# A change to a kernel

A Trainium2 kernel in raw Bass. Each change is traced through the code before it is run; then its result is given, and at the end why.

## The inputs

From the reference program:

~~~python
kernel_name = 'mk_recurrent_d2_jaxref_r4_5d000d'
~~~

The reference program's inputs, by name, type and shape:

~~~text
L0_attn_x: float32 [16, 1024, 256]
L0_attn_Wq: float32 [256, 256]
L0_attn_Wk: float32 [256, 256]
L0_attn_Wv: float32 [256, 256]
L0_attn_Wg: float32 [256, 256]
L0_attn_Wgk1: float32 [256, 16]
L0_attn_Wgk2: float32 [16, 256]
L0_attn_bgk2: float32 [256]
L0_attn_gamma: float32 [256]
L0_attn_beta: float32 [256]
L0_attn_Wout: float32 [256, 256]
L0_ffn_w_gate: float32 [256, 8]
L0_ffn_w_noise: float32 [256, 8]
L0_ffn_Wd: float32 [8, 256, 64]
L0_ffn_bd: float32 [8, 64]
L0_ffn_Wu: float32 [8, 64, 256]
L0_ffn_bu: float32 [8, 256]
L1_attn_Wq: float32 [256, 256]
L1_attn_bq: float32 [256]
L1_attn_Wk: float32 [256, 32]
L1_attn_bk: float32 [32]
L1_attn_Wv: float32 [256, 32]
L1_attn_bv: float32 [32]
L1_attn_Wo: float32 [256, 256]
L1_attn_bo: float32 [256]
L1_ffn_fast_b: float32 [16, 16]
L1_ffn_w_fc: float32 [1024, 256]
L1_ffn_w_proj: float32 [256, 1024]
L1_ffn_u: float32 [1024, 16]
L1_ffn_v: float32 [16, 256]
L1_ffn_gate: float32 []
~~~

## The kernel

This version passes the check below. Parts that the changes do not touch are left out, as marked.

~~~python
from contextlib import ExitStack
import numpy as np
import concourse.bass as bass
from concourse import mybir
F32 = mybir.dt.float32
F32R = mybir.dt.float32r
BF16 = mybir.dt.bfloat16
U32 = mybir.dt.uint32
ALU = mybir.AluOpType
ACT = mybir.ActivationFunctionType
AX = mybir.AxisListType
P = 128
D = 256
KD = D // P
S = 1024
NC = S // P
NG = S // 512
H = 16
DH = D // H
HH = H // 2
E = 8
BN = 64
EB = E * BN
RANK = 16
QB = 64
WIN = 64
HALF = WIN // 2
KW = 192
HID = 1024
MT = HID // P
EPS = 1e-5
BIG = -1e30
DV = DH + 1
def build_program(nc, a, out, n_seq):
    ctx = ExitStack()
    ctx.enter_context(nc.allow_non_contiguous_dma(reason="small transposed weights"))
    def sb(name, shape, dt=F32):
        return ctx.enter_context(nc.sbuf_tensor(name, shape, dt))
    def sem(name):
        return ctx.enter_context(nc.semaphore(name))
# ... lines 41 to 49 left out
    minus_same = sb("minus_same", [P, QB], BF16)
# ... lines 51 to 67 left out
    SH = S + 2 * HALF
# ... lines 69 to 143 left out
    xl = sb("xl", [P, NG, KD, 512], F32R)
    gk_hi = xh[:].rearrange("p g k t -> p (g k t)").rearrange("p (c d) -> p c d", d=D)
    gk_lo = xl[:].rearrange("p g k t -> p (g k t)").rearrange("p (c d) -> p c d", d=D)
    q2 = qt
    x_next = qt[:].rearrange("p k t -> p (k t)").rearrange("p (c d) -> p c d", d=D)
    am_flat = am[:].rearrange("p h t -> p (h t)")
    k2_bf = am_flat[:, 0:SH].bitcast(BF16).rearrange("p (g k) -> p g k", g=2)
    v2 = sb("v2", [P, 2 * NC, 2, DV])
    qx_bf = decay_state[:].rearrange("p b a d -> p (b a d)").bitcast(BF16).rearrange("p (h t) -> p h t", t=P)
    row_max = sb("row_max", [P, 2, H])
    shift = sb("shift", [P, 2, 2, H, QB], BF16)
    pr = xn[:, 0:4, :].rearrange("p c d -> p (c d)").rearrange("p (b h q) -> p b h q", b=2, q=QB)
    rden = sb("rden", [P, H])
    o2 = am_flat[:, SH:SH + D]
    o2t = am_flat[:, SH + D:SH + 2 * D]
    t_hi = hb[:].bitcast(F32R)
    t_st = sb("t_st", [P, NG, 512], F32R)
    qx_flat = qx[:].rearrange("p b h t -> p (b h t)")
    relu = qx_flat[:, 0:3 * 512].rearrange("p (b t) -> p b t", b=3)
    sq = qx_flat[:, 3 * 512:6 * 512].rearrange("p (b t) -> p b t", b=3)
    sq_hi = sb("sq_hi", [P, 3, 512], F32R)
    sq_lo = sb("sq_lo", [P, 3, 512], F32R)
    ft = kt[:, :, 0:512]
    z, zact, gk = am_flat.rearrange("p (c d) -> p c d", d=D), xn, attn2
    gk1_t, gk2, v_nat = (am_flat[0:RANK, i * D:(i + 1) * D] for i in range(3))
# ... lines 169 to 173 left out
    bank = [ctx.enter_context(nc.psum_tensor(f"bank{i}", [P, 512], F32)) for i in range(8)]
# ... lines 175 to 206 left out
        (u_nat[:], a["L1_ffn_u"].rearrange("(m p) r -> p m r", p=P)),
    ]
    for h in range(HH):
        loads.append((b_k2[h * DH:(h + 1) * DH, :], a["L1_attn_bk"].rearrange("(g d) -> d g", g=2)))
    for k in range(KD):
        loads.append((w_down[:, k, :].rearrange("p (e b) -> p e b", e=E),
                      a["L0_ffn_Wd"][:, k * P:(k + 1) * P, :].rearrange("e p b -> p e b")))
    names = ("xc_ok xtp_ok xt_ok zp_ok z_ok zabs_ok zexp_ok zln_ok gk_ok "
             "top_ok gsel gexp_ok gates_ok gtp_ok gt_ok qkp_ok qk_ok vg_ok kp_ok hp_ok hb_ok tg_ok sg_ok hg_ok ktok_ok "
             "qx_ok at_ok am_ok cum_ok din_ok dout_ok dst_ok vt_ok smid_ok end_ok ds_ok ssum_ok state_ok ot_ok "
             "ots_ok otok_ok o1_ok ost_ok ove_ok ors_ok onorm_ok ogam_ok obet_ok y_ok ytp_ok yt_ok s_ok hgtp_ok "
             "hgt_ok f_ok tf_ok f1_ok f2_ok x_ok "
             "st2 ve2 rs2 xn2_ok xt2p_ok xt2_ok qk2p_ok qk2_ok kbf_ok v2p_ok v2_ok qx2_ok qxb_ok sc_ok max_ok dmax_ok "
             "stp_ok pr_ok pv_ok rden_ok o2_ok o2tp_ok o2t_ok s2p_ok s2_ok xh_ok xl_ok tp_ok thi_ok tst_ok h2p_ok "
             "relu_ok sq_ok sqh_ok sql_ok pj_ok ft_ok ftp_ok tf2_ok f3_ok f4_ok y2_ok gkh_ok gkl_ok nst_ok nve_ok nrs_ok "
             "nxn_ok").split()
    s = {n: sem(n) for n in names}
    turn_banks = (0, 3, 0, 3, 0, 3, 0, 7)
    qk_banks = (1, 2, 4, 1, 5, 6, 5, 6)
    x_in = [sem(f"x_in{c}") for c in range(NC)]
    out_done = sem("out_done")
    first, last = s[names[0]].num, x_in[-1].num
    head_banks = {"before": ((4, 5, 6, 7, 4, 5, 6, 7), (0, 1, 2, 3, 0, 1, 2, 3)),
                  "body": ((0, 0, 0, 0, 0, 0, 0, 0), (0, 0, 0, 0, 1, 2, 3, 1))}
    def head_load(sp, index):
        for c in range(NC):
            sp.dma_start(x_next[:, c, :], x_dram[bass.ds(index * NC + c, 1), :, :].rearrange("o p d -> (o p) d"))\
              .then_inc(x_in[c], 16)
    def head_stats(dve, c):
        dve.wait_ge(x_in[c], 16)
        nc.vector.bn_stats(stats[:, c, :], x_next[:, c, :]).then_inc(s["nst_ok"], 1)
    def head_moments(dve):
        dve.wait_ge(s["nst_ok"], NC)
        for c in range(NC):
            nc.vector.bn_aggr(moments[:, c, :], stats[:, c, :]).then_inc(s["nst_ok"], 1)
    def head_rstd(pool):
        pool.wait_ge(s["nst_ok"], 2 * NC)
        nc.gpsimd.tensor_scalar(veps[:], moments[:, :, 1], EPS, None, ALU.add).then_inc(s["nve_ok"], 1)
        pool.wait_ge(s["nve_ok"], 1)
        nc.gpsimd.tensor_tensor(rstd[:], veps[:], minus_half[:], ALU.pow).then_inc(s["nrs_ok"], 1)
    def head_normalise(dve, c):
        if c == 0:
            dve.wait_ge(s["nrs_ok"], 1)
        nc.vector.tensor_scalar(xn[:, c, :], x_next[:, c, :], moments[:, c, 0:1], rstd[:, c:c + 1],
                                ALU.subtract, ALU.mult).then_inc(s["nxn_ok"], 1)
    def head_turn(pe, c, where="body"):
        turned = bank[head_banks[where][0][c]]
# ... lines 254 to 264 left out
    def head_turned(act, c, where="body"):
        turned = bank[head_banks[where][0][c]]
        act.wait_ge(s["xtp_ok"], c + 1)
        nc.scalar.copy(xt[:, :, c * P:(c + 1) * P], turned[:, 0:D].rearrange("p (k t) -> p k t", k=KD))\
          .then_inc(s["xt_ok"], 1)
    def head_project(pe, c, where="body"):
        out = bank[head_banks[where][1][c]]
        pe.wait_ge(s["xt_ok"], c + 1)
        if where == "before" and c >= 4:
            pe.wait_ge(s["z_ok"], 2 * (c - 3))
        elif c == 7:
            pe.wait_ge(s["z_ok"], 10)
        for cols in (slice(0, D), slice(D, D + E)):
            for k in range(KD):
                mm = nc.tensor.matmul(out[:, cols], xt[:, k, c * P:(c + 1) * P], w_z[:, k, cols],
                                      start=(k == 0), stop=(k == KD - 1))
        mm.then_inc(s["zp_ok"], 1)
    def head_logits(dve, c, where="body"):
        out = bank[head_banks[where][1][c]]
        dve.wait_ge(s["zp_ok"], c + 1)
        nc.vector.tensor_tensor(z[:, c, :], out[:, 0:D], bc_gk[:], ALU.add).then_inc(s["z_ok"], 1)
        nc.vector.tensor_copy(logits[:, c, :], out[:, D:D + E]).then_inc(s["z_ok"], 1)
# ... lines 287 to 290 left out
            def link(ins):
                done[0] += 1
                ins.then_inc(cst, 1)
                pool.wait_ge(cst, done[0])
            def band(tile, width):
                link(nc.gpsimd.affine_select(out=tile, in_=tile, compare_op=ALU.is_ge, fill=BIG, base=0,
                                             pattern=[[1, width]], channel_multiplier=-1))
                link(nc.gpsimd.affine_select(out=tile, in_=tile, compare_op=ALU.is_ge, fill=BIG, base=WIN - 1,
                                             pattern=[[-1, width]], channel_multiplier=1))
# ... lines 300 to 337 left out
            def link(ins):
                done[0] += 1
                ins.then_inc(tern, 1)
                dve.wait_ge(tern, done[0])
# ... lines 342 to 377 left out
        def _(pe):
            pe.wait_ge(w_sem, 16 * len(loads))
            for k in range(KD):
                mm = nc.tensor.matmul(bank[k][:, 0:D], gk1_t[:, k * P:(k + 1) * P], gk2[:], start=True, stop=True)
            mm.then_inc(prep_done, 1)
            for k in range(KD):
                mm = nc.tensor.matmul(bank[2 + k][:, 0:RANK], v_nat[:, k * P:(k + 1) * P], fb_t[:], start=True,
                                      stop=True)
            mm.then_inc(prep_done, 1)
        @block.sync
        def _(sp):
            for dst, src in nat_loads:
                sp.dma_start(dst, src).then_inc(nat_sem, 16)
            sp.wait_ge(prep, 1)
            for r in range(4):
                sp.dma_start(b_nat[32 * r:32 * r + E, :], a["L0_ffn_bu"]).then_inc(b_sem, 16)
            for dst, src in loads:
                sp.dma_start(dst, src).then_inc(w_sem, 16)
            head_load(sp, 0)
            sp.wait_ge(w_sem, 16 * len(loads))
# ... lines 398 to 402 left out
            def turn(parts):
                nonlocal n
                if n >= 4:
                    pe.wait_ge(tern_act, n - 3)
                for j, part in enumerate(parts):
                    mm = nc.tensor.transpose(bank[2 + n % 4][:, j * P:(j + 1) * P], part, ident[:])
                mm.then_inc(tern_pe, 1)
                n += 1
# ... lines 411 to 418 left out
        def _(act):
            for b in range(2):
                rest = slice(QB * (1 - b), QB * (2 - b))
                for parity in range(2):
                    nc.scalar.copy(shift[rest, parity, b, :, :],
                                   same_q[rest, :].unsqueeze(1).broadcast_to([QB, H, QB]))
            targets = [fc_t[:, k, m * P:(m + 4) * P] for k in range(KD) for m in range(0, MT, 4)]
            targets += [pj_t[:, m:m + 2, :].rearrange("p m d -> p (m d)") for m in range(0, MT, 2)]
            targets += [u_t[:, m * P:(m + 4) * P] for m in range(0, MT, 4)]
            for n, target in enumerate(targets):
                act.wait_ge(tern_pe, n + 1)
                nc.scalar.copy(target, bank[2 + n % 4][:]).then_inc(tern_act, 1)
        @block.gpsimd
        def _(pool):
            pool.wait_ge(tern_act, 10)
            nc.gpsimd.memset(gates[:], 0.0).then_inc(tern_clear, 1)
            head_rstd(pool)
        @block.vector
        def _(dve):
            for c in range(NC):
                head_stats(dve, c)
            head_moments(dve)
    with nc.Block() as block:
        @block.vector
        def _(dve):
            for c in range(NC):
                head_normalise(dve, c)
            for c in range(NC):
                head_logits(dve, c, "before")
        @block.gpsimd
        def _(pool):
            nc.gpsimd.memset(attn2[:, 0, 0:1], 0.0).then_inc(out_done, 1)
        @block.tensor
        def _(pe):
            for c in range(NC + 1):
                if c < NC:
                    head_turn(pe, c, "before")
                if c:
                    head_project(pe, c - 1, "before")
        @block.scalar
        def _(act):
            for c in range(NC):
                head_turned(act, c, "before")
    nc.all_engine_barrier(sems_to_clear=range(first, last + 1))
    with nc.Fori(0, n_seq) as seq:
        with nc.Block() as block:
            @block.sync
            def _(sp):
                sp.wait_ge(out_done, seq * (16 * NC) + 1)
                for c in range(NC):
                    sp.dma_start(x[:, c, :], x_dram[bass.ds(seq * NC + c, 1), :, :].rearrange("o p d -> (o p) d"))\
                      .then_inc(s["xc_ok"], 16)
                sp.wait_ge(s["qx2_ok"], 2 * NC)
                head_load(sp, (seq + 1) % n_seq)
                for c in range(NC):
                    sp.wait_ge(s["y2_ok"], c + 1)
                    sp.dma_start(out_dram[bass.ds(seq * NC + c, 1), :, :].rearrange("o p d -> (o p) d"),
                                 x[:, c, :]).then_inc(out_done, 16)
            @block.gpsimd
            def _(pool):
                def head_queries(src, c, done):
                    for half in range(2):
                        nc.gpsimd.tensor_tensor(
                            qx[:, c % 2, half * HH:(half + 1) * HH, :],
                            src[:, half:half + 1, c * P:(c + 1) * P].broadcast_to([P, HH, P]),
                            head_mask[:].unsqueeze(2).broadcast_to([P, HH, P]), ALU.mult).then_inc(s[done], 1)
                def norm_affine(c):
                    pool.wait_ge(s["ost_ok"], 2 * c + 2)
                    nc.gpsimd.tensor_scalar(o_veps[:], o_mom[:, 1:2], EPS, None, ALU.add).then_inc(s["ove_ok"], 1)
                    pool.wait_ge(s["ove_ok"], c + 1)
                    if c:
                        pool.wait_ge(s["onorm_ok"], c)
                    nc.gpsimd.tensor_tensor(o_rstd[:], o_veps[:], minus_half[:, 0:1], ALU.pow)\
                      .then_inc(s["ors_ok"], 1)
                    pool.wait_ge(s["onorm_ok"], c + 1)
                    nc.gpsimd.tensor_tensor(o_gam[:], o_norm[:], bc_gamma[:], ALU.mult).then_inc(s["ogam_ok"], 1)
                    pool.wait_ge(s["ogam_ok"], c + 1)
                    if c:
                        pool.wait_ge(s["y_ok"], c)
                    nc.gpsimd.tensor_tensor(o_bet[:], o_gam[:], bc_beta[:], ALU.add).then_inc(s["obet_ok"], 1)
                def decay_low(i):
                    pool.wait_ge(s["gkh_ok"], i + 1)
                    nc.gpsimd.tensor_tensor(gk_lo[:, 2 * i:2 * i + 2, :], gk[:, 2 * i:2 * i + 2, :],
                                            gk_hi[:, 2 * i:2 * i + 2, :].bitcast(F32), ALU.subtract)\
                      .then_inc(s["gkl_ok"], 1)
                def rstd2(part, lo, hi):
                    pool.wait_ge(s["st2"], 2 * hi)
                    nc.gpsimd.tensor_scalar(veps[:, lo:hi], moments[:, lo:hi, 1], EPS, None, ALU.add)\
                      .then_inc(s["ve2"], 1)
                    pool.wait_ge(s["ve2"], part + 1)
                    nc.gpsimd.tensor_tensor(rstd[:, lo:hi], veps[:, lo:hi], minus_half[:, lo:hi], ALU.pow)\
                      .then_inc(s["rs2"], 1)
                pool.wait_ge(s["qk_ok"], 2)
                head_queries(qt, 0, "qx_ok")
                for i in range(NC // 2):
                    decay_low(i)
                for c in range(NC):
# ... lines 516 to 519 left out
                    if c + 1 < NC:
                        pool.wait_ge(s["dst_ok"], c + 1)
                        if c:
                            pool.wait_ge(s["state_ok"], c)
                        nc.gpsimd.tensor_tensor(
                            end_mask[:], decay_state[:, c % 2, 1, :].rearrange("p (h f) -> p h f", h=2),
                            head_block[:].unsqueeze(1).broadcast_to([P, 2, P]), ALU.mult).then_inc(s["end_ok"], 1)
                        if c + 1 == 4:
                            pool.wait_ge(s["qk_ok"], 6)
                        if c:
                            pool.wait_ge(s["at_ok"], 4 * c)
                        head_queries(qt, c + 1, "qx_ok")
                rstd2(1, NC - 2, NC - 1)
                norm_affine(NC - 1)
                rstd2(2, NC - 1, NC)
                pool.wait_ge(s["qk2_ok"], 2)
                head_queries(q2, 0, "qx2_ok")
                for c in range(1, NC):
                    if c == 4:
                        pool.wait_ge(s["qk2_ok"], 6)
                    if c >= 2:
                        pool.wait_ge(s["stp_ok"], 4 * (c - 1))
                    head_queries(q2, c, "qx2_ok")
                    if c in (3, 5):
                        g = c // 4
                        pool.wait_ge(s["xh_ok"], g + 1)
                        nc.gpsimd.tensor_tensor(xl[:, g], xt[:, :, g * 512:(g + 1) * 512], xh[:, g].bitcast(F32),
                                                ALU.subtract).then_inc(s["xl_ok"], 1)
                for n in range(NG * MT):
                    pool.wait_ge(s["relu_ok"], n + 1)
                    if n >= 3:
                        pool.wait_ge(s["sql_ok"], n - 2)
                    nc.gpsimd.tensor_tensor(sq[:, n % 3, :], relu[:, n % 3, :], relu[:, n % 3, :], ALU.mult)\
                      .then_inc(s["sq_ok"], 1)
                    if n == 5:
                        head_rstd(pool)
            @block.scalar
            def _(act):
                def pair(t, i):
                    return t[:, 2 * i:2 * i + 2, :]
                def first_queries_keys(n):
                    g, which, half = n // 4, n // 2 % 2, n % 2
                    act.wait_ge(s["qkp_ok"], n + 1)
                    nc.scalar.copy((kt if which else qt)[:, half, g * 512:(g + 1) * 512], bank[4 + n % 4][:])\
                      .then_inc(s["qk_ok"], 1)
# ... lines 565 to 598 left out
                def output_turned(c):
                    act.wait_ge(s["ytp_ok"], c + 1)
                    if c:
                        act.wait_ge(s["s_ok"], c)
                    nc.scalar.copy(yt[:], bank[7][:, 0:D].rearrange("p (k t) -> p k t", k=KD))\
                      .then_inc(s["yt_ok"], 1)
# ... lines 605 to 633 left out
                def chunk_turned(c):
                    act.wait_ge(s["xt2p_ok"], c + 1)
                    nc.scalar.copy(xt[:, :, c * P:(c + 1) * P],
                                   bank[turn_banks[c]][:, 0:D].rearrange("p (k t) -> p k t", k=KD))\
                      .then_inc(s["xt2_ok"], 1)
                def queries_keys(n):
                    g, which, half = n // 4, n // 2 % 2, n % 2
                    act.wait_ge(s["qk2p_ok"], n + 1)
                    dst, bias = (kt, b_k2) if which else (q2, b_q2)
                    nc.scalar.activation(dst[:, half, g * 512:(g + 1) * 512], bank[qk_banks[n]][:],
                                         ACT.Identity, bias=bias[:, half:half + 1]).then_inc(s["qk2_ok"], 1)
                for c in range(NC - 1):
                    chunk_turned(c)
# ... lines 647 to 651 left out
                def attention_turned(c):
                    act.wait_ge(s["o2tp_ok"], c + 1)
                    if c:
                        act.wait_ge(s["s2p_ok"], c)
                    nc.scalar.copy(o2t, bank[0][:, 0:D])\
                      .then_inc(s["o2t_ok"], 1)
                def queries_bf(c, half):
                    act.wait_ge(s["qx2_ok"], 2 * c + half + 1)
                    if c:
                        act.wait_ge(s["sc_ok"], 8 * c)
                    nc.scalar.copy(qx_bf[:, half * HH:(half + 1) * HH, :],
                                   qx[:, c % 2, half * HH:(half + 1) * HH, :]).then_inc(s["qxb_ok"], 1)
                queries_bf(0, 0)
                queries_bf(0, 1)
                for n in range(4, 8):
                    queries_keys(n)
                for c in range(NC):
                    for u in range(4):
                        n = 4 * c + u
                        act.wait_ge(s["stp_ok"], n + 1)
                        if n >= 2:
                            act.wait_ge(s["pv_ok"], n - 1)
# ... lines 674 to 680 left out
                def squares(n):
                    act.wait_ge(s["sq_ok"], n + 1)
                    if n >= 3:
                        act.wait_ge(s["pj_ok"], n - 2)
                    nc.scalar.copy(sq_hi[:, n % 3, :], sq[:, n % 3, :]).then_inc(s["sqh_ok"], 1)
                def ffn_scaled(g):
                    act.wait_ge(s["pj_ok"], (g + 1) * MT)
                    if g:
                        act.wait_ge(s["ftp_ok"], 4 * g)
                    for o in range(KD):
                        nc.scalar.activation(ft[:, o, :], bank[5 + o][:], ACT.Identity, scale=scale_pj[:, o:o + 1])\
                          .then_inc(s["ft_ok"], 1)
                def ffn_tanh(c):
                    act.wait_ge(s["ftp_ok"], c + 1)
                    if c:
                        act.wait_ge(s["f3_ok"], c)
                    nc.scalar.activation(tanh_f[:], bank[7 if c % 2 else 4][:, 0:D], ACT.Tanh, scale=0.5)\
                      .then_inc(s["tf2_ok"], 1)
# ... lines 699 to 717 left out
            def _(dve):
# ... lines 719 to 728 left out
                dve.wait_ge(s["gsel"], 2)
                nc.vector.reciprocal(g_top[:, 0, :], gden[:]).then_inc(s["gsel"], 1)
                dve.wait_ge(s["gsel"], 3)
                nc.vector.tensor_tensor(g_top[:, 1, :], gexp[:], g_top[:, 0, :], ALU.mult).then_inc(s["gsel"], 1)
                for r in range(2):
                    nc.vector.tensor_tensor(g_hit[:, r], top_f[:, :, r:r + 1].broadcast_to([P, NC, E]),
# ... lines 735 to 761 left out
                def gated_output(c):
                    dve.wait_ge(s["obet_ok"], c + 1)
                    dve.wait_ge(s["sg_ok"], c + 1)
                    if c:
                        dve.wait_ge(s["ytp_ok"], c)
                    nc.vector.tensor_tensor(y_tok[:], o_bet[:], silu_g[:, c % 2, :], ALU.mult)\
                      .then_inc(s["y_ok"], 1)
                def normalise_output(c):
                    dve.wait_ge(s["ors_ok"], c + 1)
                    if c:
                        dve.wait_ge(s["ogam_ok"], c)
                    nc.vector.tensor_scalar(o_norm[:], o_tok[:], o_mom[:, 0:1], o_rstd[:], ALU.subtract, ALU.mult)\
                      .then_inc(s["onorm_ok"], 1)
                def finish_chunk(c):
# ... lines 776 to 779 left out
                    nc.vector.scalar_tensor_tensor(sf[:], f_gate[:], 0.125, bank[6][:, 0:D], ALU.mult,
                                                   ALU.mult).then_inc(s["f2_ok"], 1)
                    dve.wait_ge(s["f2_ok"], c + 1)
                    nc.vector.tensor_add(x[:, c, :], x[:, c, :], sf[:]).then_inc(s["x_ok"], 1)
                    dve.wait_ge(s["x_ok"], c + 1)
                    nc.vector.bn_stats(stats[:, c, :], x[:, c, :]).then_inc(s["st2"], 1)
                    dve.wait_ge(s["st2"], 2 * c + 1)
                    nc.vector.bn_aggr(moments[:, c, :], stats[:, c, :]).then_inc(s["st2"], 1)
                def normalise2(c):
                    nc.vector.tensor_scalar(xn[:, c, :], x[:, c, :], moments[:, c, 0:1], rstd[:, c:c + 1],
                                            ALU.subtract, ALU.mult).then_inc(s["xn2_ok"], 1)
                def causal_scores(c, j):
                    dve.wait_ge(s["at_ok"], 4 * c + j + 1)
                    if c and j == 0:
                        dve.wait_ge(s["ot_ok"], c)
                    nc.vector.tensor_tensor(am[:, 4 * j:4 * j + 4, :],
                                            bank[5 + j % 2][:].rearrange("p (h t) -> p h t", t=P),
                                            causal[:].unsqueeze(1).broadcast_to([P, 4, P]), ALU.mult)\
                      .then_inc(s["am_ok"], 1)
                for c in range(NC):
# ... lines 800 to 809 left out
                    nc.vector.scalar_tensor_tensor(silu_g[:, c % 2, :], tanh_g[:], 1.0, bank[0][:, D:2 * D],
                                                   ALU.add, ALU.mult).then_inc(s["sg_ok"], 1)
                    dve.wait_ge(s["hp_ok"], c + 1)
                    if c:
# ... lines 814 to 831 left out
                    nc.vector.tensor_tensor(state_mid[:], state[:],
                                            decay_state[:, c % 2, 0, :].rearrange("p (h f) -> p h f", h=2),
                                            ALU.mult).then_inc(s["smid_ok"], 1)
                    causal_scores(c, 3)
                    if c + 1 < NC:
# ... lines 837 to 844 left out
                    else:
                        dve.wait_ge(s["rs2"], 1)
                        for b in range(NC - 2):
                            normalise2(b)
# ... lines 849 to 863 left out
                    if c == NC - 1:
                        dve.wait_ge(s["rs2"], 2)
                        normalise2(NC - 2)
                    normalise_output(c)
# ... lines 868 to 870 left out
                def keys_bf(g):
                    dve.wait_ge(s["qk2_ok"], 4 * g + 4)
                    pad = HALF + S if g else 0
                    nc.vector.memset(k2_bf[:, :, pad:pad + HALF], 0.0).then_inc(s["kbf_ok"], 1)
                    lo = HALF + g * 512
                    nc.vector.tensor_copy(k2_bf[:, :, lo:lo + 512], k2[:, :, lo:lo + 512]).then_inc(s["kbf_ok"], 1)
                finish_chunk(NC - 1)
                dve.wait_ge(s["rs2"], 3)
                normalise2(NC - 1)
                def low_rank(g):
                    dve.wait_ge(s["tp_ok"], g + 1)
                    t_bank = bank[0 if g else 5]
                    nc.vector.tensor_copy(t_hi, t_bank[:]).then_inc(s["thi_ok"], 1)
                    nc.vector.tensor_copy(t_st[0:64, g, :], t_bank[0:64, :]).then_inc(s["tst_ok"], 1)
                    dve.wait_ge(s["thi_ok"], g + 1)
                    nc.vector.tensor_tensor(t_st[64:128, g, :], t_bank[64:128, :], t_hi[64:128, :].bitcast(F32),
                                            ALU.subtract).then_inc(s["tst_ok"], 1)
                def largest(c, r):
                    dve.wait_ge(s["sc_ok"], 8 * c + r + 1)
                    if c >= 2 and r == 0:
                        dve.wait_ge(s["dmax_ok"], 4 * c - 4)
                    for j in range(2):
                        rough = bank[1 + r % 4][:, j * KW:(j + 1) * KW]
                        ins = nc.vector.tensor_tensor_reduce(
                            out=rough, in0=rough, in1=chunk_band[:], scale=1.0, scalar=BIG, op0=ALU.add,
                            op1=ALU.max, accum_out=row_max[:, c % 2, 2 * r + j:2 * r + j + 1])
                    ins.then_inc(s["max_ok"], 1)
                def diagonal(c, half):
                    heads = slice(half * HH, (half + 1) * HH)
                    dve.wait_ge(s["max_ok"], 8 * c + 4 * half + 4)
                    if c >= 2:
                        dve.wait_ge(s["stp_ok"], 4 * c - 6 + 2 * half)
                    for b in range(2):
                        rows = slice(b * QB, (b + 1) * QB)
                        nc.vector.tensor_tensor(
                            shift[rows, c % 2, b, heads, :], minus_same[rows, :].unsqueeze(1).broadcast_to([QB, HH, QB]),
                            row_max[rows, c % 2, heads].unsqueeze(2).broadcast_to([QB, HH, QB]), ALU.mult)\
                          .then_inc(s["dmax_ok"], 1)
                def attention_out(c):
                    dve.wait_ge(s["pv_ok"], 4 * c + 4)
                    if c:
                        dve.wait_ge(s["o2_ok"], c)
                    o_bank = bank[7][:, 0:H * DV].rearrange("p (h d) -> p h d", d=DV)
                    nc.vector.reciprocal(rden[:], o_bank[:, :, DH]).then_inc(s["rden_ok"], 1)
                    dve.wait_ge(s["rden_ok"], c + 1)
                    if c:
                        dve.wait_ge(s["o2tp_ok"], c)
                    nc.vector.tensor_tensor(o2.rearrange("p (h d) -> p h d", d=DH), o_bank[:, :, 0:DH],
                                            rden[:].unsqueeze(2).broadcast_to([P, H, DH]), ALU.mult)\
                      .then_inc(s["o2_ok"], 1)
                def attention_bias(c):
                    dve.wait_ge(s["s2p_ok"], c + 1)
                    nc.vector.tensor_tensor(attn2[:, c, :], bank[0][:, D:2 * D], bc_o2[:], ALU.add)\
                      .then_inc(s["s2_ok"], 1)
                low_rank(0)
                keys_bf(0)
                for half in range(2):
                    for r in range(4 * half, 4 * half + 4):
                        largest(0, r)
                    diagonal(0, half)
                dve.wait_ge(s["v2p_ok"], 1)
                even = bank[0][:, 0:(NC + 1) * 2 * DH].rearrange("p (w g d) -> p w g d", g=2, d=DH)
                for g in range(2):
                    for dst, src, parity, first in ((slice(0, P), slice(0, P), 0, 0), (slice(0, QB), slice(QB, P), 1, 0),
                                                    (slice(QB, P), slice(0, QB), 1, 1)):
                        rows = dst.stop - dst.start
                        nc.vector.tensor_tensor(
                            v2[dst, parity:2 * NC:2, g, 0:DH], even[src, first:first + NC, g, :],
                            bc_v2[src, g * DH:(g + 1) * DH].unsqueeze(1).broadcast_to([rows, NC, DH]), ALU.add)\
                          .then_inc(s["v2_ok"], 1)
                dve.wait_ge(s["v2_ok"], 6)
                nc.vector.memset(v2[0:HALF, 0, :, 0:DH], 0.0).then_inc(s["v2_ok"], 1)
                nc.vector.memset(v2[P - HALF:P, 2 * NC - 1, :, 0:DH], 0.0).then_inc(s["v2_ok"], 1)
                for c in range(NC):
                    if c:
# ... lines 946 to 963 left out
                def finish2(c):
# ... lines 965 to 967 left out
                    nc.vector.scalar_tensor_tensor(f_gate[:], tanh_f[:], 1.0, bank[7 if c % 2 else 4][:, 0:D],
                                                   ALU.add, ALU.mult).then_inc(s["f3_ok"], 1)
                    dve.wait_ge(s["f3_ok"], c + 1)
                    if c:
# ... lines 972 to 1007 left out
            def _(pe):
                def token_major(dst, c, w):
                    for k in range(KD):
                        mm = nc.tensor.matmul(dst, xt[:, k, c * P:(c + 1) * P], w[:, k, :], start=(k == 0),
                                              stop=(k == KD - 1))
                    return mm
# ... lines 1014 to 1022 left out
                def cumulate(c):
                    pe.wait_ge(s["gkl_ok"], c // 2 + 1)
                    if c == 0:
                        pe.wait_ge(s["qk_ok"], 5)
                    else:
                        pe.wait_ge(s["dst_ok"], c)
                    for i, out in enumerate((bank[3][:, 0:D], bank[4][:, 0:D], bank[4][:, D:2 * D])):
                        nc.tensor.matmul(out, cumulator[:, i, :], gk_hi[:, c, :], start=True, stop=False)
                        mm = nc.tensor.matmul(out, cumulator[:, i, :], gk_lo[:, c, :], start=False, stop=True)
                    mm.then_inc(s["cum_ok"], 1)
# ... lines 1033 to 1038 left out
                def output_turn(c):
                    pe.wait_ge(s["y_ok"], c + 1)
                    for k in range(KD):
                        mm = nc.tensor.transpose(bank[7][:, k * P:(k + 1) * P], y_tok[:, k * P:(k + 1) * P],
                                                 ident[:])
                    mm.then_inc(s["ytp_ok"], 1)
                def attention_token_major(c):
                    pe.wait_ge(s["ots_ok"], c + 1)
                    for k in range(KD):
                        mm = nc.tensor.transpose(bank[7][:, D + k * P:D + (k + 1) * P], ot[:, k, :], ident[:])
                    mm.then_inc(s["otok_ok"], 1)
                def output_project(c):
                    pe.wait_ge(s["yt_ok"], c + 1)
                    for k in range(KD):
                        mm = nc.tensor.matmul(bank[6][:, 0:D], yt[:, k, :], w_out[:, k, :], start=(k == 0),
                                              stop=(k == KD - 1))
                    mm.then_inc(s["s_ok"], 1)
                for c in range(NC):
# ... lines 1057 to 1059 left out
                    if c + 1 < NC:
                        pe.wait_ge(*((s["ktok_ok"], c) if c else (s["gt_ok"], 1)))
                        if c == 0 or c == 4:
                            pe.wait_ge(s["qk_ok"], 8 if c else 4)
                        for half in range(2):
                            mm = nc.tensor.transpose(bank[1][:, half * P:(half + 1) * P],
                                                     kt[:, half, c * P:(c + 1) * P], ident[:])
                        mm.then_inc(s["kp_ok"], 1)
                    pe.wait_ge(*((s["hgt_ok"], c) if c else (s["gt_ok"], 2)))
                    token_major(bank[2][:], c, w_down).then_inc(s["hp_ok"], 1)
                    for j in range(4):
# ... lines 1071 to 1124 left out
                def chunk_turn(c):
                    pe.wait_ge(s["xn2_ok"], c + 1)
                    if c >= 2:
                        pe.wait_ge(s["xt2_ok"], c - 1)
                    for k in range(KD):
                        mm = nc.tensor.transpose(bank[turn_banks[c]][:, k * P:(k + 1) * P],
                                                 xn[:, c, k * P:(k + 1) * P], ident[:])
                    mm.then_inc(s["xt2p_ok"], 1)
                def queries_keys(n):
                    g, which, half = n // 4, n // 2 % 2, n % 2
                    pe.wait_ge(s["xt2_ok"], 4 * g + 4)
                    if n == 3:
                        pe.wait_ge(s["qk2_ok"], 1)
                    elif n == 4:
                        pe.wait_ge(s["tst_ok"], 2)
                    elif n == 5:
                        pe.wait_ge(s["f2_ok"], NC)
                    elif n >= 6:
                        pe.wait_ge(s["qk2_ok"], n - 1)
                    for k in range(KD):
                        w = w_k2r[:, k, half].rearrange("p r d -> p (r d)") if which \
                            else w_q2[:, k, half * P:(half + 1) * P]
                        mm = nc.tensor.matmul(bank[qk_banks[n]][:], w, xt[:, k, g * 512:(g + 1) * 512],
                                              start=(k == 0), stop=(k == KD - 1))
                    mm.then_inc(s["qk2p_ok"], 1)
                def window_values(lo, hi):
                    for j in range(lo, hi):
                        rows = P if j < NC else QB
                        for k in range(KD):
                            mm = nc.tensor.matmul(bank[0][0:rows, j * 2 * DH:(j + 1) * 2 * DH],
                                                  xt2[:, k, j * P:j * P + rows], w_kv2[:, k, 1, :],
                                                  start=(k == 0), stop=(k == KD - 1))
                    return mm
                def low_rank(g):
                    for k in range(KD):
                        mm = nc.tensor.matmul(bank[0 if g else 5][:], w_low[:, k, :],
                                              xt[:, k, g * 512:(g + 1) * 512], start=(k == 0), stop=(k == KD - 1))
                    mm.then_inc(s["tp_ok"], 1)
                def attention_turn(c):
                    pe.wait_ge(s["o2_ok"], c + 1)
                    if c:
                        pe.wait_ge(s["s2_ok"], c)
                    for k in range(KD):
                        mm = nc.tensor.transpose(bank[0][:, k * P:(k + 1) * P], o2[:, k * P:(k + 1) * P], ident[:])
                    mm.then_inc(s["o2tp_ok"], 1)
                def attention_project(c):
                    pe.wait_ge(s["o2t_ok"], c + 1)
                    for k in range(KD):
                        mm = nc.tensor.matmul(bank[0][:, D:2 * D], o2t[:, k * P:(k + 1) * P], w_o2[:, k, :],
                                              start=(k == 0), stop=(k == KD - 1))
                    mm.then_inc(s["s2p_ok"], 1)
                def rough_scores(c, r):
                    n = 8 * c + r
                    pe.wait_ge(s["qxb_ok"], 2 * c + r // 4 + 1)
                    if n >= 4:
                        pe.wait_ge(s["max_ok"], n - 3)
                    for j in range(2):
                        mm = nc.tensor.matmul(bank[1 + r % 4][:, j * KW:(j + 1) * KW], qx_bf[:, 2 * r + j, :],
                                              k2_bf[:, r // 4, c * P:c * P + KW], start=True, stop=True)
                    mm.then_inc(s["sc_ok"], 1)
                def scores(n):
                    c, g, b = n // 4, n // 2 % 2, n % 2
                    if n >= 2:
                        pe.wait_ge(s["pr_ok"], n - 1)
                    pe.wait_ge(s["dmax_ok"], 4 * c + 2 * g + b + 1)
                    st = bank[5 + n % 2][:]
                    nc.tensor.matmul(st, band_or_one[:, b, :], shift[:, c % 2, b, g * HH:(g + 1) * HH, :],
                                     start=True, stop=False)
                    nc.tensor.matmul(st, k2[:, g, c * P + b * QB:c * P + b * QB + P],
                                     qx[:, c % 2, g * HH:(g + 1) * HH, b * QB:(b + 1) * QB], start=False, stop=True)\
                      .then_inc(s["stp_ok"], 1)
                def values(n):
                    c, g, b = n // 4, n // 2 % 2, n % 2
                    pe.wait_ge(s["pr_ok"], n + 1)
                    if n % 4 == 0 and c:
                        pe.wait_ge(s["o2_ok"], c)
                    for h in range(HH):
                        col = (g * HH + h) * DV
                        mm = nc.tensor.matmul(bank[7][b * QB:(b + 1) * QB, col:col + DV], pr[:, n % 2, h, :],
                                              v2[:, 2 * c + b, g, :], start=True, stop=True)
                    mm.then_inc(s["pv_ok"], 1)
                pe.wait_ge(s["sg_ok"], NC)
                pe.wait_ge(s["dout_ok"], NC)
                for c in range(NC - 1):
                    chunk_turn(c)
                queries_keys(0)
                output_turn(NC - 1)
                queries_keys(1)
                output_project(NC - 1)
                queries_keys(2)
                queries_keys(3)
# ... lines 1216 to 1219 left out
                queries_keys(4)
                pe.wait_ge(s["kbf_ok"], 2)
                for r in range(4):
                    rough_scores(0, r)
# ... lines 1224 to 1227 left out
                queries_keys(7)
                window_values(7, NC + 1).then_inc(s["v2p_ok"], 1)
                pe.wait_ge(s["qk2_ok"], 8)
                for c in range(NC):
                    scores(4 * c)
# ... lines 1233 to 1235 left out
                    if c == 0:
                        pe.wait_ge(s["v2_ok"], 8)
                    values(4 * c)
                    if c:
                        attention_project(c - 1)
                    if c == 2:
                        pe.wait_ge(s["kbf_ok"], 4)
                    if c + 1 < NC:
                        rough_scores(c + 1, 0)
# ... lines 1245 to 1276 left out
                def project(n):
                    m = n % MT
                    pe.wait_ge(s["sql_ok"], n + 1)
                    if n == MT:
                        pe.wait_ge(s["ft_ok"], KD)
                    for o in range(KD):
                        for part in (sq_hi, sq_lo):
                            mm = nc.tensor.matmul(bank[5 + o][:], pj_t[:, m, o * P:(o + 1) * P], part[:, n % 3, :],
                                                  start=(m == 0 and part is sq_hi),
                                                  stop=(m == MT - 1 and part is sq_lo), skip_group_check=True)
                    mm.then_inc(s["pj_ok"], 1)
                def ffn_turn(c):
                    if c % 4 == 0:
                        pe.wait_ge(s["ft_ok"], KD * (c // 4 + 1))
                    if c >= 2:
                        pe.wait_ge(s["f3_ok"], c - 1)
                    j = c % 4
                    for k in range(KD):
                        mm = nc.tensor.transpose(bank[7 if c % 2 else 4][:, k * P:(k + 1) * P],
                                                 ft[:, k, j * P:(j + 1) * P], ident[:])
                    mm.then_inc(s["ftp_ok"], 1)
# ... lines 1298 to 1332 left out
        def _(sp):
            sp.wait_ge(out_done, 16 * NC * n_seq + 1)
    ctx.close()
_OUT = (16, S, D)
def kernel(**inputs):
# ... lines 1338 to 1341 left out
    for name, value in inputs.items():
# ... lines 1343 to 1345 left out
        args[name] = nc.dram_tensor(f"in_{name}", v.shape, mybir.dt.from_np(v.dtype), kind="ExternalInput").ap()
    out = nc.dram_tensor("out_0", _OUT, F32, kind="ExternalOutput").ap()
# ... lines 1348 to 1351 left out
~~~

## The check

Each version is built for the chip and then run in the instruction-level simulator with its race detector on. The run must end, and the outputs must be finite and agree with the reference within bounds. A version can fail by a data race, a semaphore race, a deadlock, NaN or inf, wrong values, a read of memory that it has not written, or a refusal by the build. The simulator fills memory that was never written with NaN and refuses most reads of bytes that still belong to an earlier tile. The race detector takes semaphore waits and drains, with what follows from them, as order. Queue order serves between TensorE's matmuls and transposes, except in the row-tile case below; on another engine it does not order a compute instruction's write after an earlier compute instruction's read, whatever the distance. It also counts as data races, when nothing orders them, two engines on one PSUM bank and 32-partition quadrant, reads included; two matmuls from different row tiles of one tiling mode into one bank and quadrant; and two Pool instructions in which different Q7 cores both read or both write the same 16 partitions, the cores being counted from each operand's start partition. A wait on an engine's compute instruction covers its earlier compute instructions. Most reads of SBUF or PSUM bytes last written under another tensor's name are refused, padding included.

## Change 1, to the kernel above

~~~diff
--- before.py
+++ after.py
@@ -153,7 +153,7 @@
     row_max = sb("row_max", [P, 2, H])
     shift = sb("shift", [P, 2, 2, H, QB], BF16)
     pr = xn[:, 0:4, :].rearrange("p c d -> p (c d)").rearrange("p (b h q) -> p b h q", b=2, q=QB)
-    rden = sb("rden", [P, H])
+    rden = sb("rden", [QB, 2, H])
     o2 = am_flat[:, SH:SH + D]
     o2t = am_flat[:, SH + D:SH + 2 * D]
     t_hi = hb[:].bitcast(F32R)
@@ -216,7 +216,7 @@
              "qx_ok at_ok am_ok cum_ok din_ok dout_ok dst_ok vt_ok smid_ok end_ok ds_ok ssum_ok state_ok ot_ok "
              "ots_ok otok_ok o1_ok ost_ok ove_ok ors_ok onorm_ok ogam_ok obet_ok y_ok ytp_ok yt_ok s_ok hgtp_ok "
              "hgt_ok f_ok tf_ok f1_ok f2_ok x_ok "
-             "st2 ve2 rs2 xn2_ok xt2p_ok xt2_ok qk2p_ok qk2_ok kbf_ok v2p_ok v2_ok qx2_ok qxb_ok sc_ok max_ok dmax_ok "
+             "st2 ve2 rs2 xn2_ok xt2p_ok xt2_ok qk2p_ok qk2_ok kbf_ok v2p_ok v2_ok qx2_ok qxb_ok sc_ok max_ok dmax_ok dmax2_ok "
              "stp_ok pr_ok pv_ok rden_ok o2_ok o2tp_ok o2t_ok s2p_ok s2_ok xh_ok xl_ok tp_ok thi_ok tst_ok h2p_ok "
              "relu_ok sq_ok sqh_ok sql_ok pj_ok ft_ok ftp_ok tf2_ok f3_ok f4_ok y2_ok gkh_ok gkl_ok nst_ok nve_ok nrs_ok "
              "nxn_ok").split()
@@ -532,6 +532,15 @@
                 rstd2(1, NC - 2, NC - 1)
                 norm_affine(NC - 1)
                 rstd2(2, NC - 1, NC)
+                def diagonal(c, half):
+                    heads, rows = slice(half * HH, (half + 1) * HH), slice(QB, P)
+                    pool.wait_ge(s["max_ok"], 8 * c + 4 * half + 4)
+                    if c >= 2:
+                        pool.wait_ge(s["stp_ok"], 4 * c - 6 + 2 * half)
+                    nc.gpsimd.tensor_tensor(
+                        shift[rows, c % 2, 1, heads, :], minus_same[rows, :].unsqueeze(1).broadcast_to([QB, HH, QB]),
+                        row_max[rows, c % 2, heads].unsqueeze(2).broadcast_to([QB, HH, QB]), ALU.mult)\
+                      .then_inc(s["dmax2_ok"], 1)
                 pool.wait_ge(s["qk2_ok"], 2)
                 head_queries(q2, 0, "qx2_ok")
                 for c in range(1, NC):
@@ -540,6 +549,11 @@
                     if c >= 2:
                         pool.wait_ge(s["stp_ok"], 4 * (c - 1))
                     head_queries(q2, c, "qx2_ok")
+                    if c == 1:
+                        diagonal(0, 0)
+                        diagonal(0, 1)
+                    diagonal(c, 0)
+                    diagonal(c, 1)
                     if c in (3, 5):
                         g = c // 4
                         pool.wait_ge(s["xh_ok"], g + 1)
@@ -888,9 +902,10 @@
                 def largest(c, r):
                     dve.wait_ge(s["sc_ok"], 8 * c + r + 1)
                     if c >= 2 and r == 0:
-                        dve.wait_ge(s["dmax_ok"], 4 * c - 4)
+                        dve.wait_ge(s["dmax_ok"], 2 * c - 2)
+                        dve.wait_ge(s["dmax2_ok"], 2 * c - 2)
                     for j in range(2):
-                        rough = bank[1 + r % 4][:, j * KW:(j + 1) * KW]
+                        rough = bank[1 + (8 * c + r) % 3][:, j * KW:(j + 1) * KW]
                         ins = nc.vector.tensor_tensor_reduce(
                             out=rough, in0=rough, in1=chunk_band[:], scale=1.0, scalar=BIG, op0=ALU.add,
                             op1=ALU.max, accum_out=row_max[:, c % 2, 2 * r + j:2 * r + j + 1])
@@ -900,24 +915,26 @@
                     dve.wait_ge(s["max_ok"], 8 * c + 4 * half + 4)
                     if c >= 2:
                         dve.wait_ge(s["stp_ok"], 4 * c - 6 + 2 * half)
-                    for b in range(2):
-                        rows = slice(b * QB, (b + 1) * QB)
-                        nc.vector.tensor_tensor(
-                            shift[rows, c % 2, b, heads, :], minus_same[rows, :].unsqueeze(1).broadcast_to([QB, HH, QB]),
-                            row_max[rows, c % 2, heads].unsqueeze(2).broadcast_to([QB, HH, QB]), ALU.mult)\
-                          .then_inc(s["dmax_ok"], 1)
+                    rows = slice(0, QB)
+                    nc.vector.tensor_tensor(
+                        shift[rows, c % 2, 0, heads, :], minus_same[rows, :].unsqueeze(1).broadcast_to([QB, HH, QB]),
+                        row_max[rows, c % 2, heads].unsqueeze(2).broadcast_to([QB, HH, QB]), ALU.mult)\
+                      .then_inc(s["dmax_ok"], 1)
                 def attention_out(c):
                     dve.wait_ge(s["pv_ok"], 4 * c + 4)
                     if c:
-                        dve.wait_ge(s["o2_ok"], c)
-                    o_bank = bank[7][:, 0:H * DV].rearrange("p (h d) -> p h d", d=DV)
-                    nc.vector.reciprocal(rden[:], o_bank[:, :, DH]).then_inc(s["rden_ok"], 1)
-                    dve.wait_ge(s["rden_ok"], c + 1)
-                    if c:
-                        dve.wait_ge(s["o2tp_ok"], c)
-                    nc.vector.tensor_tensor(o2.rearrange("p (h d) -> p h d", d=DH), o_bank[:, :, 0:DH],
-                                            rden[:].unsqueeze(2).broadcast_to([P, H, DH]), ALU.mult)\
-                      .then_inc(s["o2_ok"], 1)
+                        dve.wait_ge(s["o2_ok"], 2 * c)
+                    for b in range(2):
+                        o_bank = bank[4 if b else 7][0:QB, 0:H * DV].rearrange("p (h d) -> p h d", d=DV)
+                        nc.vector.reciprocal(rden[:, b, :], o_bank[:, :, DH]).then_inc(s["rden_ok"], 1)
+                    for b in range(2):
+                        o_bank = bank[4 if b else 7][0:QB, 0:H * DV].rearrange("p (h d) -> p h d", d=DV)
+                        dve.wait_ge(s["rden_ok"], 2 * c + b + 1)
+                        if c and b == 0:
+                            dve.wait_ge(s["o2tp_ok"], c)
+                        nc.vector.tensor_tensor(
+                            o2[b * QB:(b + 1) * QB, :].rearrange("p (h d) -> p h d", d=DH), o_bank[:, :, 0:DH],
+                            rden[:, b, :].unsqueeze(2).broadcast_to([QB, H, DH]), ALU.mult).then_inc(s["o2_ok"], 1)
                 def attention_bias(c):
                     dve.wait_ge(s["s2p_ok"], c + 1)
                     nc.vector.tensor_tensor(attn2[:, c, :], bank[0][:, D:2 * D], bc_o2[:], ALU.add)\
@@ -1161,7 +1178,7 @@
                                               xt[:, k, g * 512:(g + 1) * 512], start=(k == 0), stop=(k == KD - 1))
                     mm.then_inc(s["tp_ok"], 1)
                 def attention_turn(c):
-                    pe.wait_ge(s["o2_ok"], c + 1)
+                    pe.wait_ge(s["o2_ok"], 2 * c + 2)
                     if c:
                         pe.wait_ge(s["s2_ok"], c)
                     for k in range(KD):
@@ -1176,17 +1193,17 @@
                 def rough_scores(c, r):
                     n = 8 * c + r
                     pe.wait_ge(s["qxb_ok"], 2 * c + r // 4 + 1)
-                    if n >= 4:
-                        pe.wait_ge(s["max_ok"], n - 3)
+                    if n >= 3:
+                        pe.wait_ge(s["max_ok"], n - 2)
                     for j in range(2):
-                        mm = nc.tensor.matmul(bank[1 + r % 4][:, j * KW:(j + 1) * KW], qx_bf[:, 2 * r + j, :],
+                        mm = nc.tensor.matmul(bank[1 + n % 3][:, j * KW:(j + 1) * KW], qx_bf[:, 2 * r + j, :],
                                               k2_bf[:, r // 4, c * P:c * P + KW], start=True, stop=True)
                     mm.then_inc(s["sc_ok"], 1)
                 def scores(n):
                     c, g, b = n // 4, n // 2 % 2, n % 2
                     if n >= 2:
                         pe.wait_ge(s["pr_ok"], n - 1)
-                    pe.wait_ge(s["dmax_ok"], 4 * c + 2 * g + b + 1)
+                    pe.wait_ge(s["dmax2_ok" if b else "dmax_ok"], 2 * c + g + 1)
                     st = bank[5 + n % 2][:]
                     nc.tensor.matmul(st, band_or_one[:, b, :], shift[:, c % 2, b, g * HH:(g + 1) * HH, :],
                                      start=True, stop=False)
@@ -1197,10 +1214,10 @@
                     c, g, b = n // 4, n // 2 % 2, n % 2
                     pe.wait_ge(s["pr_ok"], n + 1)
                     if n % 4 == 0 and c:
-                        pe.wait_ge(s["o2_ok"], c)
+                        pe.wait_ge(s["o2_ok"], 2 * c)
                     for h in range(HH):
                         col = (g * HH + h) * DV
-                        mm = nc.tensor.matmul(bank[7][b * QB:(b + 1) * QB, col:col + DV], pr[:, n % 2, h, :],
+                        mm = nc.tensor.matmul(bank[4 if b else 7][0:QB, col:col + DV], pr[:, n % 2, h, :],
                                               v2[:, 2 * c + b, g, :], start=True, stop=True)
                     mm.then_inc(s["pv_ok"], 1)
                 pe.wait_ge(s["sg_ok"], NC)
~~~

### Trace

1. Hunks in order.
- `rden` goes from [128,16] to [64,2,16].
- A new semaphore `dmax2_ok` joins `names`.
- Pool gains `diagonal(c, half)`: it writes `shift[64:128, c%2, 1, heads]`, reads `minus_same` and `row_max`, waits on `max_ok` and `stp_ok`, and increments `dmax2_ok`.
- The Pool loop calls the diagonals after `head_queries(q2, c)`.
- DVE `largest`: waits on `dmax_ok` and `dmax2_ok` at 2c-2; bank becomes `1 + (8c+r) % 3`.
- DVE `diagonal` keeps only b=0. `attention_out` reads banks 7 and 4, rows 0:64, with two increments each of `rden_ok` and `o2_ok`.
- PE `attention_turn` waits `o2_ok` 2c+2.
- PE `rough_scores` uses banks 1..3 and waits `max_ok` n-2. `scores` picks `dmax2_ok` or `dmax_ok`.
- PE `values` waits `o2_ok` 2c; b=1 writes `bank[4][0:64]`.

2. Semaphore. `dmax2_ok` is allocated inside `names`, so its number lies between `first` and `last` like its neighbours. The per-sequence clear inside the `Fori` is not printed.

3. Pool order and counts. After `head_queries(q2,0)`:
- c=1: hq(1), diag(0,0), diag(0,1), diag(1,0), diag(1,1), so `dmax2_ok` reaches 4.
- c=2: wait `stp_ok` 4, hq(2), diag(2,0), diag(2,1), reaching 6.
- c=7: reaching 16.

So diag(c,g) is increment 2c+g+1, which matches the wait in `scores`, `2 * c + g + 1`. DVE `dmax_ok` now rises once per half and gives the same count. `largest(c,0)` waits 2c-2: for c=2 that is 2, both diagonals of chunk 0, which read `row_max[:, 0]`. This closes the write-after-read on both engines.

4. Can Pool block in a cycle?
- diag(1,0) needs `max_ok` 12, so rough_scores(1,3), `qxb_ok` 3 and `qx2_ok` 3, given by hq(1) earlier on Pool. diag(1,1) needs `max_ok` 16, with hq(1) already issued.
- hq(2) follows diag(1,1) and needs `stp_ok` 4 anyway. Its first consumers on PE are rough_scores(2,·), which PE issues in loop trip c=1.
- PE's scores(5) needs `dmax2_ok` 3 and scores(7) needs 4. These need only rough_scores(1,·), which the original `dmax_ok` waits also required before those scores.
- diag(2,0) waits `stp_ok` 2 and diag(2,1) waits 4, both already covered by the wait for 4.
- Middle trip c=4: `qk2_ok` 6, `stp_ok` 12, hq(4), then diagonals needing `max_ok` 36 and 40.
- At c=3 the `xl` write now comes after diag(3,1), behind `xh_ok` 1, and diag(4,·) comes behind that wait. The producer of `xh_ok` and the consumer of `xl_ok` are in omitted lines. hq(4) already stood behind `xh_ok` and itself precedes `max_ok` 36, so diag(4,·) adds no dependence on that side.
- The sync wait `qx2_ok` 16 comes from hq(7), after diag(6,1), and depends on no load that sync issues after it.

The printed lines show no cycle through Pool.

5. Three rough-score banks, start-up.
- rough_scores n=0,1,2 use banks 1,2,3. n=3 uses bank 1 and waits `max_ok` 1, which is `largest(0,0)` on bank 1. n=4 uses bank 2 and waits 2. n=8 uses bank 3 and waits 6 (n=5, bank 3). n=63 uses bank 1 and waits 61 (n=60, bank 1). DVE uses the same formula.
- The new wait at n=3 comes before PE's `queries_keys(7)`. DVE reaches `largest(0,0)` after `low_rank(0)` and `keys_bf(0)`, and PE has already waited `kbf_ok` 2, so it can be met.
- `qk_banks` gives n=3 bank 1. `kbf_ok` 2 follows `qk2_ok` 4, so ACT has finished reading banks 1, 2 and 4. First uses of banks 1 to 3 are the same r=0,1,2 as before.
- In the steady loop, rough_scores(c+1,r) now needs `largest` three back instead of four. The interleaving of these calls on PE and DVE is left out (lines 946 to 963, 1233 to 1235, 1245 to 1276), so a cycle there can be neither shown nor excluded.

6. Bank 4.
- First write: values(1). The last earlier printed user is ACT `queries_keys(2)`, ordered by PE's wait `qk2_ok` 8.
- Within a chunk, values(4c+1) and values(4c+3) write disjoint columns with start=True, which clears bits and not data. `attention_out(c)` waits `pv_ok` 4c+4.
- Next chunk: values(4c) waits `o2_ok` 2c, which counts both multiplies of chunk c-1. values(4c+1) follows in PE order after that wait.
- Later, `ffn_turn(0)` writes bank 4 after `ft_ok` 2. PE's `attention_turn(7)` waits `o2_ok` 16; its place relative to the FFN is in omitted lines. Whether `hidden` uses bank 4 while attention still runs is also left out.

7. `attention_out` operands.
- Reciprocal: one PSUM input on partitions 0:64, output `rden[:, b, :]` on 0:64.
- Multiply: one PSUM input and one SBUF input, both starting at partition 0. For b=1 the output is `o2[64:128]`. The Trainium skill ("VectorE: DVE Perf Modes") says the back end compares the start partitions of the SBUF inputs, and its model of held instructions treats the output's quadrant as separate state. Only one SBUF input exists here. Whether a 64-partition shift of the output is accepted the Trainium skill does not say; the `v2` lines read `even[64:128]` into `v2[0:64]`, which is supporting evidence only.
- `rden` is written before its read: wait `rden_ok` 2c+b+1, so 1 and 2 at c=0, 15 and 16 at c=7.
- Write-after-read on `rden`: `o2_ok` 2c. On `o2`: `o2tp_ok` c, waited before b=0 and so before b=1.

8. Pool `diagonal` operands. All are SBUF and all start at partition 64: in0 bf16, in1 fp32, output bf16.
- Cross-core rule: cores count from each operand's start partition. diag(c,0) and diag(c,1) both read `minus_same[64:128]` and `row_max[64:128]` from 64, so each partition group meets the same core in both.
- Do other Pool instructions touch these partitions from start 0? `head_queries` and the `xl` subtract start at 0, so partitions 64 to 79 fall to core 4 there and core 0 in `diagonal`. They touch `qx`, `q2`, `head_mask`, `xt`, `xh` and `xl`, with no byte in common with `shift`, `row_max` or `minus_same`. A data race is two accesses to the same memory, so on that reading no conflict arises. If the rule went by partitions alone, hq(1) followed by diag(0,0) would be caught unless its `max_ok` wait ordered them, and `max_ok` 4 does not follow hq(1). This stays open as a risk.
- Read of `row_max`: `max_ok` 8c+4·half+4 covers both `j` instructions of the four `largest` calls.
- Write of `shift` after PE's read: chunk c-2, b=1, half 0 is n=4c-7, count 4c-6; half 1 is n=4c-5, count 4c-4. Both match `4 * c - 6 + 2 * half`.
- Prologue: ACT writes `shift[rest, parity, b]`, for b=1 rows 0:64, disjoint from Pool's rows. The writer of `minus_same` is in the set-up, before `all_engine_barrier`.

9. Removed b=1 on DVE. scores(b=1) no longer waits on `dmax_ok`. It reads `shift[:, c%2, 1]`, written only by Pool and the prologue, so `dmax2_ok` suffices.

10. Weighing. Every recounted wait matches its producer, and no fault follows with certainty from the printed lines. The open risks, in the order met, are a refusal of the shifted `o2[64:128]` output, the cross-core rule on Pool, a cycle from the three-bank rotation, and an unseen user of bank 4. The riskiest new access is `values` writing `bank[4][0:QB]` against DVE's reads, closed by `pe.wait_ge(s["o2_ok"], 2 * c)`. The forecast is a pass.

Verdict before the run: it passes the check (chance of passing: 62 in 100).

### Result

The version failed with a data race.

~~~text
RaceCondition: Serialization hazard (Pool instruction with Q7 core 4 reading SBUF partitions 64-79 then Pool instruction with Q7 core 0 reading SBUF partitions 64-79): the earlier instruction is Pool instruction #127 and engine Pool is only synchronized with Pool instructions through #124 when the current instruction issues; two Q7 cores both reading, or both writing, the same 16 SBUF partitions at the same time can corrupt data and hang the Pool engine (seen on trn2 hardware). Make the Pool engine wait for the earlier instruction's completion before it issues the current one.
Earlier instruction:
I-927 :  PL TensorTensor out=[dt.float32@qx_set+3072:[[4096, 128], [1, 1024]]] in=[dt.float32@qt_set+1152:[[2048, 128], [0, 8], [1, 128]], dt.float32@head_mask_set:[[8, 128], [1, 8], [0, 128]]] op=AluOpType.mult  update:S[qx2_ok]++1
Current instruction:
I-929 :  PL TensorTensor wait:S[max_ok]>=4 out=[dt.bfloat16@shift_set+263168:[[4096, 64], [1, 512]]] in=[dt.bfloat16@minus_same_set+4096:[[64, 64], [0, 8], [1, 64]], dt.float32@row_max_set+2048:[[32, 64], [1, 8], [0, 64]]] op=AluOpType.mult  update:S[dmax2_ok]++1
~~~

## Trying a fix

Step 8 named this open risk. I-927 is `head_queries(q2, 1)`, half 1, counted from partition 0; I-929 is `diagonal(0, 0)`, counted from 64. `max_ok` 4 does not cover `qx2_ok` 4. The reverse order, including the `xl` subtract, needs `dmax2_ok` 2c+2 after the diagonals.

~~~diff
--- before.py
+++ after.py
@@ -550,4 +550,5 @@
                         pool.wait_ge(s["stp_ok"], 4 * (c - 1))
                     head_queries(q2, c, "qx2_ok")
+                    pool.wait_ge(s["qx2_ok"], 2 * c + 2)
                     if c == 1:
                         diagonal(0, 0)
@@ -555,4 +556,5 @@
                     diagonal(c, 0)
                     diagonal(c, 1)
+                    pool.wait_ge(s["dmax2_ok"], 2 * c + 2)
                     if c in (3, 5):
                         g = c // 4
~~~

`qx2_ok` reaches 4 at c=1 and 16 at c=7, and its wait covers the earlier `xl` subtract. `dmax2_ok` likewise reaches 4 and 16 before the next full-partition Pool instruction. Both waits are for instructions Pool has already issued, so they need no later producer. The remaining risks are an omitted user of bank 4 or a cycle from the three-bank rotation, either of which the first race could have hidden. Chance of passing: 80 in 100.

The patched version passed the check.

The `qx2_ok` wait orders the reported pair and the `dmax2_ok` wait orders the reverse one. With both in place the check found no race between Pool instructions, and neither the three-bank rotation nor bank 4 failed it; the patched version was not run on a chip. It cures the fault and keeps the change. It gives up overlap on Pool between the diagonals and the full-partition instructions around them. Neither wait was tested alone. The `dmax2_ok` wait could also stand at the end of `diagonal`.

## Why change 1 failed

The check's own rule decides: two unordered Pool instructions may not read, or write, the same 16 partitions from different Q7 cores, and no shared byte is needed. Before the change, the printed Pool neighbours of `head_queries` all started at partition 0, so core and partitions agreed. The message says that such an overlap can corrupt data and hang the Pool engine, as seen on trn2 hardware.

The trace in hindsight. Step 8 found the pair and the cores, then set them aside: "A data race is two accesses to the same memory, so on that reading no conflict arises." The check words this case by partitions only ("both read or both write the same 16 partitions"), and that two reads suffice already shows that it is no ordinary byte race.

The step's later remark that `max_ok` 4 does not follow hq(1) completed the proof. For c from 2 the gap is the same: `max_ok` 8c+4 implies only `qx2_ok` 2c+1, the first half of `head_queries(q2, c)`.

Step 8 also skipped the reverse order, a diagonal before the next `head_queries`. There `stp_ok` 4c before `head_queries(q2, c + 1)` implies only `dmax2_ok` 2c, while the diagonals of chunk c bring it to 2c+2.

Step 10 put the rule second among the open risks and called bank 4 the riskiest access. Its sentence that "no fault follows with certainty from the printed lines" was false. The patched version leaves the `o2[64:128]` output, the three-bank rotation and bank 4 unchanged.

To carry over. When a change adds a Pool instruction whose operands start at another partition than those of nearby Pool instructions, see whether two different cores then read, or write, the same 16 partitions. Where they do, the later instruction must be ordered after the earlier one's completion, by a wait or an explicit drain, or by what follows from one. Check this for the instructions before the new one and for those after it. The check's cross-core rule goes by 16-partition groups, so disjoint tensors and read-only operands do not close it.
